# Rework of the edge loop's pipeline: leaky ReLU split across ScalarE and TensorE, the gathered-row add moved to VectorE, TensorE and ScalarE steps reordered

A Trainium2 kernel in raw Bass, reviewed for correctness before it was run.

## The reference

~~~python
import numpy as np
import jax
import jax.numpy as jnp
def _softmax(x, axis=-1):
    return jax.nn.softmax(x, axis=axis)
def _gelu(x):
    return jax.nn.gelu(x, approximate=True)
def _silu(x):
    return jax.nn.silu(x)
def _sigmoid(x):
    return jax.nn.sigmoid(x)
def _layernorm(x, axis=-1, eps=1e-05):
    m = jnp.mean(x, axis=axis, keepdims=True)
    v = jnp.var(x, axis=axis, keepdims=True)
    return (x - m) / jnp.sqrt(v + eps)
def _scatter_add(tgt, idx, src, axis=0):
    return tgt.at[idx].add(src)
def _segment_sum(src, seg, n):
    return jax.ops.segment_sum(src, seg, n)
kernel_name = 'mk_gnn_resnorm_d1_gnn_r8_120e50'
def setup_inputs(seed: int=0):
    np.random.seed(seed)
    _w = jnp.asarray
    def _rec_inputs():
        import jax
        import jax.numpy as jnp
        _gk = jax.random.key(seed)
        x = -0.000202 + 1 * jax.random.normal(jax.random.fold_in(_gk, 1), (6250, 128), jnp.float32)
        src = jax.random.randint(jax.random.fold_in(_gk, 2), (100000,), 0, 6250, jnp.int32)
        dst = jnp.minimum((6250 * jax.random.uniform(jax.random.fold_in(_gk, 3), (100000,)) ** 2.0).astype(jnp.int32), 49999)
        _o = jnp.argsort(dst, stable=True)
        src = src[_o]
        dst = dst[_o]
        edge_attr_128 = -8.16379e-05 + 0.999858 * jax.random.normal(jax.random.fold_in(_gk, 12), (100000, 128), jnp.float32)
        return (x, src, dst, edge_attr_128)
    x, src, dst, edge_attr_128 = _rec_inputs()
    def _L0_gnn_setup():
        import jax, jax.numpy as jnp
        import numpy as np
        N, E, D = (6250, 100000, 128)
        SLOPE = 0.2
        key = jax.random.key(seed)
        ks = jax.random.split(key, 8)
        x = jax.random.normal(ks[0], (N, D), dtype=jnp.float32)
        alpha = jax.random.normal(ks[1], (E, D), dtype=jnp.float32)
        Wl = jax.random.normal(ks[2], (D, D), dtype=jnp.float32) / np.sqrt(D).astype(np.float32)
        bl = jax.random.normal(ks[3], (D,), dtype=jnp.float32) * 0.01
        Wr = jax.random.normal(ks[4], (D, D), dtype=jnp.float32) / np.sqrt(D).astype(np.float32)
        br = jax.random.normal(ks[5], (D,), dtype=jnp.float32) * 0.01
        src = jax.random.randint(ks[6], (E,), 0, N, dtype=jnp.int64)
        dst = jax.random.randint(ks[7], (E,), 0, N, dtype=jnp.int64)
        return {'x': x, 'alpha': alpha, 'Wl': Wl, 'bl': bl, 'Wr': Wr, 'br': br, 'src': src, 'dst': dst}
    _L0_gnn_all = _L0_gnn_setup()
    _L0_gnn_in = {k: v for k, v in _L0_gnn_all.items() if k in ('Wl', 'bl', 'Wr', 'br')}
    del _L0_gnn_all
    return {'x': x, 'src': src, 'dst': dst, 'edge_attr_128': edge_attr_128, 'L0_gnn_Wl': _L0_gnn_in['Wl'], 'L0_gnn_bl': _L0_gnn_in['bl'], 'L0_gnn_Wr': _L0_gnn_in['Wr'], 'L0_gnn_br': _L0_gnn_in['br']}
def reference(x, src, dst, edge_attr_128, L0_gnn_Wl, L0_gnn_bl, L0_gnn_Wr, L0_gnn_br):
    import jax
    import jax.numpy as jnp
    def _L0_gnn_ref(x, alpha, Wl, bl, Wr, br, src, dst):
        import jax, jax.numpy as jnp
        import numpy as np
        N, E, D = (6250, 100000, 128)
        SLOPE = 0.2
        n_nodes = x.shape[0]
        hl = x @ Wl.T + bl
        hr = x @ Wr.T + br
        s = (jnp.take(hl, src, axis=0) + jnp.take(hr, dst, axis=0)) * alpha
        s = jnp.where(s >= 0, s, SLOPE * s)
        smax = jax.ops.segment_max(s, dst, num_segments=n_nodes)
        e = jnp.exp(s - jnp.take(smax, dst, axis=0))
        denom = jax.ops.segment_sum(e, dst, num_segments=n_nodes)
        att = e / jnp.take(denom, dst, axis=0)
        msg = jnp.take(x, src, axis=0) * att
        return jax.ops.segment_sum(msg, dst, num_segments=n_nodes)
    x = _layernorm(x + _L0_gnn_ref(x, edge_attr_128, L0_gnn_Wl, L0_gnn_bl, L0_gnn_Wr, L0_gnn_br, src, dst), axis=-1)
    return x
_drawn_inputs = setup_inputs
def setup_inputs(seed=0):
    import zlib
    import numpy as np
    out = dict(_drawn_inputs(seed))
    spreads = {}
    factors = {'L0_gnn_bl': 8.0, 'L0_gnn_br': 8.0}
    for name, (base, spread) in spreads.items():
        noise = np.random.default_rng([zlib.crc32(name.encode()), seed]).standard_normal(out[name].shape)
        drawn = base * np.exp(spread * noise) if base else spread * noise
        out[name] = jnp.asarray(drawn.astype(out[name].dtype))
    for name, factor in factors.items():
        out[name] = (out[name] * factor).astype(out[name].dtype)
    return out
~~~

## The kernel before

This version passed the check below.

Parts that the change does not touch are left out, as marked.

~~~python
def build_gnn_layer(nc, x, src, dst, edge_attr, w_left, b_left, w_right, b_right, out):
    from contextlib import ExitStack
    import concourse.bass as bass
    from concourse import mybir
    f32, i32, bf16 = mybir.dt.float32, mybir.dt.int32, mybir.dt.bfloat16
    ALU = mybir.AluOpType
    ACT = mybir.ActivationFunctionType
    EngineType = mybir.EngineType
    P = 128
    N, D = x.shape
    E = src.shape[0]
    BLOCKS = -(-N // P)
    ROWS_LAST = N - (BLOCKS - 1) * P
    WIDE = 4
    CHUNKS = -(-E // (8 * P)) * 8
    SHORT = CHUNKS * P - E
    CR, SR = CHUNKS // 8, SHORT // 8
    SPLIT = SHORT * (P - 1)
    PAIRS = CHUNKS + BLOCKS - 1
    STEPS = PAIRS // WIDE
    PR = PAIRS // 8
    GE = WIDE * P
    ROW = 2 * D
    SLOTS = 8
    ATTRS = 5
    LINES = 5
    EDGES = 8
    FIRST = 6
    LEAD = 5
    FRONT = 16
    BIG = 1.0e38
    SLOPE = 0.2
    EPS = 1.0e-5
    TINY = 1.0e-15
    FAR = 16384.0
    CW = 2 * P + 1
    CH = 7
    QUAD = 4
    EARLY = 3
    SHARED = 8
    MOST = 4
    QUADS = -(-BLOCKS // QUAD)
    ACC = (BLOCKS + WIDE - 1) * P
    SPARE = ACC
    RECIP = [STEPS - 7, STEPS - 5, STEPS - 4, STEPS - 3, STEPS - 2, STEPS - 1, STEPS]
    READY = [(CH * (c + 1) + CHUNKS - 2) // WIDE for c in range(CH)]
# ... lines 47 to 49 left out
    rows_dram = nc.dram_tensor("gather_rows", [N, ROW], f32, kind="Internal").ap()
    chunk_dram = nc.dram_tensor("chunk_rows", [CHUNKS, CW], i32, kind="Internal").ap()
    line_dram = nc.dram_tensor("step_lines", [STEPS, 5 * GE], bf16, kind="Internal").ap()
    ctx = ExitStack()
    with ctx:
        def sb(name, shape, dt=f32):
            return ctx.enter_context(nc.sbuf_tensor(name, shape, dt))
        def pb(name, shape=(P, 512), dt=f32):
            return ctx.enter_context(nc.psum_tensor(name, list(shape), dt))
        def sem(name):
            return ctx.enter_context(nc.semaphore(name))
# ... lines 61 to 66 left out
        x_all, left_all = table[:, :, 0:D], table[:, :, D:ROW]
        attr = sb("attr", [P, ATTRS, WIDE, D])
        line = sb("line", [P, LINES, GE + 2], bf16)
        edge = sb("edge", [P, EDGES, GE], bf16)
        nodeT = sb("nodeT", [P, P], bf16)
        xg = sb("xg", [P, SLOTS, WIDE, ROW])
        srcT = sb("srcT", [P, PAIRS], i32)
        onehot = sb("onehot", [P, 3, WIDE, P])
        onehotT = sb("onehotT", [P, 2, WIDE * P], bf16)
        v = sb("v", [P, WIDE * D])
        s = sb("s", [P, 2, WIDE, D])
        B = sb("B", [P, 3, GE])
        z = sb("z", [P, 2, GE])
        gap = sb("gap", [P, 2])
        factor = sb("factor", [P, 2])
        had = sb("had", [P, 2, 1])
        ex = sb("ex", [P, 2, 2, WIDE, D])
        step_t = sb("step_t", [P, STEPS * 4], i32)
        step_pe = sb("step_pe", [33, STEPS + 4, 8], i32)
        ident = sb("ident", [P, P])
# ... lines 87 to 121 left out
        hits = xg_f[0:CR, 3072:3072 + PAIRS].bitcast(bf16).rearrange("p (a k) -> p a k", a=2)
        pair_i = attr_f[0:PR, 0:8 * CW].bitcast(i32).rearrange("p (t c) -> p t c", t=8)
        dst_f = flat(ex[:, 0, :, :, :])[0:PR, :].rearrange("p (t e) -> p t e", t=8)
        dst_rows = xg_f[0:CR, 6656:7680].bitcast(i32).rearrange("p (j e) -> p j e", j=8)
        prev_dst = dst_rows[:, :, 0]
        src_f = xg_f[0:PR, 2048:3072].rearrange("p (t e) -> p t e", t=8)
        lines = xg_f[0:PR, 5120:5120 + 5 * GE].bitcast(bf16).rearrange("p (s h e) -> p s h e", s=2, h=5)
        diff = onehot[0:PR, 0:2, :, :].rearrange("p a i n -> p (a i) n")
        rel2 = B[0:PR, 0:2, :].rearrange("p a e -> p (a e)").rearrange("p (t e) -> p t e", t=8)
        sq = s[0:PR, :, :, :].rearrange("p a i d -> p a (i d)")
        halves = lambda a: a.rearrange("p (s j) e -> p s (j e)", s=2)
        y = attr_f[:, 0:2 * CH * D].rearrange("p (c b d) -> p c b d", c=2, b=CH)
        ps_u = [pb("ps_u0"), pb("ps_u1")]
        ps_sT = pb("ps_sT")
        ps_q = pb("ps_q")
        ps_z = pb("ps_z")
        ps_w = pb("ps_w", (P, 2, 512))
        ps_F = pb("ps_F")
        ps_x = [ps_z, ps_F]
# ... lines 141 to 148 left out
        c_set = sem("c_set"); c_id = sem("c_id"); c_iota = sem("c_iota"); c_done = sem("c_done"); node_ok = sem("node_ok"); p_in = sem("p_in"); none_ok = sem("none_ok")
        w_in_s = sem("w_in_s"); b_in_s = sem("b_in_s"); x_in = [sem(f"x_in{i}") for i in range(CH)]
        chunks_out = sem("chunks_out"); hits_ok = sem("hits_ok");
        col_ps = sem("col_ps"); at_ok = sem("at_ok"); pair_in = sem("pair_in"); srcf_ok = sem("srcf_ok")
        rel_ok = sem("rel_ok"); sq_ok = sem("sq_ok"); high_ok = sem("high_ok"); t_ps = sem("t_ps"); src_sb = sem("src_sb"); lines_ok = sem("lines_ok")
        lines_out = sem("lines_out"); more_out = sem("more_out"); step_ok = sem("step_ok"); step_in = sem("step_in")
        right_ps = sem("right_ps"); r_ok = sem("r_ok"); rv_ok = sem("rv_ok"); zero_ok = sem("zero_ok"); edge_set = sem("edge_set"); wT_ps = sem("wT_ps"); wT_sb = sem("wT_sb")
        xT_ps = sem("xT_ps"); xT_sb = sem("xT_sb"); h_ps = sem("h_ps"); left_ok = sem("left_ok"); high_r = sem("high_r"); mid_ps = sem("mid_ps"); mid_r = sem("mid_r"); low_ps = sem("low_ps"); bias_ok = sem("bias_ok"); edge_ok = sem("edge_ok");
        rows_out = [sem(f"rows_out{i}") for i in range(QUADS)]; dv = sem("dv"); const_ok = sem("const_ok")
        spare_ok = sem("spare_ok")
        attr_in = [sem(f"attr_in{i}") for i in range(ATTRS)]
        line_in = [sem(f"line_in{i}") for i in range(LINES)]
        edge_in = [sem(f"edge_in{i}") for i in range(EDGES)]
        rows_in = [sem(f"rows_in{i}") for i in range(SLOTS)]
        q_ps = sem("q_ps"); qT_ps = sem("qT_ps"); oh_ok = sem("oh_ok"); ohT_ok = sem("ohT_ok")
        u_ps = sem("u_ps"); v_ok = sem("v_ok"); s_ok = sem("s_ok"); sT_ps = sem("sT_ps")
        F_ok = sem("F_ok"); B_ok = sem("B_ok"); z_ok = sem("z_ok"); gap_ok = sem("gap_ok"); fixed = sem("fixed"); had_ok = sem("had_ok")
        z_ps = sem("z_ps"); e_ok = sem("e_ok"); e2_ok = sem("e2_ok"); factor_ok = sem("factor_ok"); msg_ok = sem("msg_ok")
        sums_ps = sem("sums_ps"); kept = sem("kept"); rest_ok = sem("rest_ok")
        xf_in = [sem(f"xf_in{i}") for i in range(CH)]
        ratio_ok = sem("ratio_ok"); recip_ok = sem("recip_ok"); near_ok = sem("near_ok"); log_ok = sem("log_ok"); yv_ok = sem("yv_ok"); o_ps = sem("o_ps"); shift_ok = sem("shift_ok")
        stats_ok = sem("stats_ok"); rstd_ok = sem("rstd_ok"); y_ok = sem("y_ok"); var_ok = sem("var_ok"); logs_ok = sem("logs_ok")
        out_s = [sem("out_s0"), sem("out_s1")]
        xf = [xg[:, c, :, :].rearrange("p i d -> p (i d)")[:, 0:CH * D]
              .rearrange("p (b d) -> p b d", b=CH) for c in range(CH)]
        SURE = "the tables are counted on the chip from dst, whose values are nodes"
# ... lines 175 to 179 left out
        LAST = (SPARE, BLOCKS * P, P, BLOCKS * P)
        def has(k):
            return 0 <= k < STEPS
        block = ctx.enter_context(nc.Block())
        @block.sync
        def _(sp):
            sp.dma_start(w_in[:, 0, :], w_left).then_inc(w_in_s, 16)
            sp.dma_start(w_in[:, 1, :], w_right).then_inc(w_in_s, 16)
            for c in range(CH):
# ... lines 189 to 197 left out
                if c == 0:
                    for h, b_in in ((0, b_left), (1, b_right)):
                        sp.dma_start(bias[:, h, :], b_in.rearrange("(a n) -> a n", a=1).broadcast_to([P, D])).then_inc(b_in_s, 16)
                if c == 1:
                    sp.dma_start(chunk_dram[0:SHORT, 0:P], bass.AP(src.tensor, 0, [[P - 1, SHORT], [1, P]])).then_inc(chunks_out, 16)
                    sp.dma_start(chunk_dram[SHORT:CHUNKS, 0:P], src[SPLIT:E].rearrange("(c e) -> c e", e=P)).then_inc(chunks_out, 16)
                    sp.dma_start(chunk_dram[1:SHORT, P:CW], bass.AP(dst.tensor, P - 2, [[P - 1, SHORT - 1], [1, P + 1]]))\
# ... lines 205 to 223 left out
            sp.wait_ge(zero_ok, 1)
            sp.dma_start(step_pe[32:33, 0:STEPS, 0:4].rearrange("a (p s) c -> a p s c", s=2), step_i[:, 1, :, :]).then_inc(step_in, 16)
            sp.dma_start(step_pe[32:33, 4:STEPS + 4, 4:8].rearrange("a (p s) c -> a p s c", s=2), step_i[:, 2, :, :])\
                .then_inc(step_in, 16)
            sp.wait_ge(step_in, 64)
            def attr_of(k):
                first = regs(EngineType.SP, step_t[0:1, 4 * k:4 * k + 4], (E - P,) * 4)
                if k >= ATTRS:
                    sp.wait_ge(v_ok, k - ATTRS + 1)
                for i in range(WIDE):
                    sp.dma_start(attr[:, k % ATTRS, i, :], edge_attr[bass.ds(first[i], P), :])\
                        .then_inc(attr_in[k % ATTRS], 16)
            def edge_of(k):
                if k >= EDGES:
                    sp.wait_ge(q_ps, k - EDGES + 1)
                    sp.wait_ge(qT_ps, k - EDGES + 1)
                if k < FIRST:
                    sp.dma_start(edge[2:6, k, :], lines[k // 2:k // 2 + 1, k % 2, 1:5, :]).then_inc(edge_in[k], 16)
                else:
                    sp.dma_start(edge[2:6, k % EDGES, :], line_dram[k:k + 1, GE:5 * GE].rearrange("a (r e) -> (a r) e", r=4))\
                        .then_inc(edge_in[k % EDGES], 16)
            def line_of(k):
                if k >= LINES:
                    sp.wait_ge(B_ok, k - LINES + 1)
                sp.dma_start(line[:, k % LINES, 0:GE], line_dram[k:k + 1, 0:GE].broadcast_to([P, GE]))\
                    .then_inc(line_in[k % LINES], 16)
# ... lines 250 to 258 left out
            sp.dma_start(line_dram[2 * FRONT:STEPS].rearrange("(p s) c -> p (s c)", s=2),
                         lines[FRONT:PR].rearrange("p s h e -> p (s h e)")).then_inc(more_out, 16)
            attr_of(2)
            sp.wait_ge(lines_out, 16)
# ... lines 263 to 270 left out
            for c in range(CH):
                b0, b1 = c * CH, min((c + 1) * CH, BLOCKS - 1)
                sp.wait_ge(msg_ok, STEPS - SLOTS + 1 + c)
                if c == CH - 1:
                    sp.dma_start(xf[c][0:ROWS_LAST, CH - 1, :], x[(BLOCKS - 1) * P:N, :]).then_inc(xf_in[c], 16)
# ... lines 276 to 289 left out
        def _(pool):
            nc.gpsimd.memset(ident[:, :], 0.0).then_inc(c_id, 1)
            nc.gpsimd.iota(iota_i, [[1, 8], [8, PR]], base=0, channel_multiplier=0).then_inc(c_iota, 1)
            nc.gpsimd.iota(eight_i[:, :], [[1, 8]], base=0, channel_multiplier=8).then_inc(c_iota, 1)
# ... lines 294 to 304 left out
            G = nc.gpsimd
# ... lines 306 to 330 left out
            for k in range(STEPS):
# ... lines 332 to 338 left out
                if k >= SLOTS:
                    pool.wait_ge(msg_ok, k - SLOTS + 1)
                for i in range(WIDE):
                    pool.indirect_dma_start(
                        out=xg[:, k % SLOTS, i, :], out_offset=None, in_=rows_dram,
                        in_offset=bass.IndirectOffsetOnAxis(ap=srcT[:, k * WIDE + i:k * WIDE + i + 1], axis=0),
                    ).then_inc(rows_in[k % SLOTS], 16)
            for c in range(CH):
                cols = slice(c * CH * P, (c + 1) * CH * P)
                pool.wait_ge(recip_ok, c + 1)
                G.tensor_tensor(acc[:, 1, cols], acc[:, 1, cols], recip[:, cols], ALU.mult).then_inc(near_ok, 1)
                G.tensor_tensor(acc[:, 0, cols], acc[:, 0, cols], recip[:, cols], ALU.mult).then_inc(near_ok, 1)
        @block.tensor
        def _(pe):
# ... lines 353 to 355 left out
            for h in range(2):
                nc.tensor.transpose(ps_wT[:, h * D:(h + 1) * D], w_in[:, h, :], ident[:, :]).then_inc(wT_ps, 1)
            def flip(q):
                blocks = range(q * QUAD, min((q + 1) * QUAD, BLOCKS))
# ... lines 360 to 363 left out
                for b in blocks:
                    last = nc.tensor.transpose(ps_x[q % 2][:, (b % QUAD) * P:(b % QUAD + 1) * P],
                                               x_all[:, b, :], ident[:, :])
                last.then_inc(xT_ps, 1)
            def left(q):
                pe.wait_ge(xT_sb, q + 1)
# ... lines 370 to 372 left out
                for i in range(n):
                    last = nc.tensor.matmul(ps_left[q % 2][:, i * D:(i + 1) * D], xT_all[:, q * QUAD + i, :],
                                            wT[:, 0:D], start=(i == 0), stop=(i == n - 1), skip_group_check=True)
                last.then_inc(h_ps, 1)
            def right_of(q):
                if q == 1:
# ... lines 379 to 386 left out
                for i in range(n):
                    last = nc.tensor.matmul(ps_right[q % 4][:, i * D:(i + 1) * D], xT_all[:, q * QUAD + i, :],
                                            wT[:, D:2 * D], start=(i == 0), stop=False, skip_group_check=True)
                last.then_inc(right_ps, 1)
            def less(q, h):
                if h == 0:
# ... lines 393 to 396 left out
                nc.tensor.matmul(ps_right[q % 4][:, 0:n * D], minus_b[:, :], right[:, q * QUAD:q * QUAD + n, h, :],
                                 start=False, stop=(h == 1), skip_group_check=True).then_inc(mid_ps if h == 0 else low_ps, 1)
            def rights(t):
                if t < QUADS:
# ... lines 401 to 405 left out
            def across(tile, t0, bank):
                for t in range(4):
                    last = nc.tensor.transpose(bank[:, t * PR:(t + 1) * PR], tile[:, t0 + t, :], ident[0:PR, 0:PR])
                last.then_inc(t_ps, 1)
            flip(0)
            flip(1)
            pe.wait_ge(wT_sb, 1)
            for q in range(QUADS):
# ... lines 414 to 416 left out
                if q == 2:
                    pe.wait_ge(hits_ok, 8)
                    for t in range(8):
                        last = nc.tensor.matmul(ps_col[0:PR, t:t + 1], hits[:, 1, t * PR:(t + 1) * PR], ones_b[0:CR, 0:1],
                                                start=(t == 0), stop=(t == 7), skip_group_check=True)
                    last.then_inc(col_ps, 1)
            pe.wait_ge(xT_sb, QUADS)
            pe.wait_ge(srcf_ok, 1)
# ... lines 425 to 435 left out
            pe.wait_ge(src_sb, 2)
            pe.wait_ge(spare_ok, 1)
            pe.wait_ge(step_in, 64)
            pe.wait_ge(c_set, 2)
            def opening(c):
                pe.wait_ge(xf_in[c], 16 + 16 * (c == CH - 1))
                if c == 0:
                    pe.wait_ge(v_ok, STEPS)
                if c == 1:
                    pe.wait_ge(z_ok, STEPS)
                    pe.wait_ge(oh_ok, STEPS)
                if c == 2:
                    pe.wait_ge(msg_ok, STEPS)
                if c == 3:
                    pe.wait_ge(kept, STEPS)
                if c >= 4:
                    pe.wait_ge(y_ok, c - 3)
# ... lines 453 to 455 left out
            def products(c):
                pe.wait_ge(ratio_ok, c + 1)
                for bank, b0, n in zip(ps_y[c % 4], (0, QUAD), (QUAD, CH - QUAD)):
                    for i in range(n):
                        at = (c * CH + b0 + i) * P
                        last = nc.tensor.matmul(bank[:, i * D:(i + 1) * D], acc[:, 1, at:at + P],
                                                minus[:, :], start=False, stop=(i == n - 1))
                last.then_inc(o_ps, 1)
            def body(k):
                if has(k + 1):
                    pe.wait_ge(s_ok, k + 2)
                    if k >= 0:
                        pe.wait_ge(z_ok, k + 1)
                    for i in range(WIDE):
                        last = nc.tensor.transpose(ps_sT[:, i * P:(i + 1) * P], s[:, (k + 1) % 2, i, :], ident[:, :])
                    last.then_inc(sT_ps, 1)
                if has(k + 3) or has(k - 1):
                    numbers = regs(EngineType.PE, step_pe[32:33, k + 3, :], (BLOCKS - 1,) * 4 + ((WIDE - 1) * P,) * 4)
                    at, place = numbers[0:4], numbers[4:8]
                if has(k):
                    j = k % EDGES
                    pe.wait_ge(ohT_ok, min(k + 4, STEPS))
                    if k >= 1 and not has(k + 3):
                        pe.wait_ge(oh_ok, k)
                    for i in range(WIDE):
                        last = nc.tensor.matmul(ps_q[:, i * P:(i + 1) * P], edge[:, j, i * P:(i + 1) * P], node[:, :],
                                                start=(i == 0), stop=(i == WIDE - 1), skip_group_check=True)
                    last.then_inc(q_ps, 1)
                if has(k):
                    pe.wait_ge(z_ok, k + 1)
                    if k >= 1:
                        pe.wait_ge(msg_ok, k)
                    for i in range(WIDE):
                        last = nc.tensor.transpose(ps_z[:, i * D:(i + 1) * D], z[:, k % 2, i * P:(i + 1) * P], ident[:, :])
                    last.then_inc(z_ps, 1)
                if has(k + 3):
                    u, j = ps_u[(k + 3) % 2], (k + 3) % SLOTS
                    if k >= -1:
                        pe.wait_ge(v_ok, k + 2)
                    pe.wait_ge(rows_in[j], 64 * ((k + 3) // SLOTS + 1))
                    nc.tensor.matmul(u[:, :], ident[:, :], xg[:, j, :, D:ROW], start=True, stop=False)
                    pe.wait_ge(ohT_ok, k + 4)
                    for i in range(WIDE):
                        for h in range(3):
                            last = nc.tensor.matmul(u[:, i * D:(i + 1) * D], onehotT[:, (k + 3) % 2, i * P:(i + 1) * P],
                                                    right[:, bass.ds(at[i], 1), h, :].rearrange("p a d -> p (a d)"),
                                                    start=False, stop=(i == WIDE - 1 and h == 2))
                    last.then_inc(u_ps, 1)
                if has(k + 4):
                    j = (k + 4) % EDGES
                    pe.wait_ge(edge_in[j], 16 * ((k + 4) // EDGES + 1))
                    if k >= 0:
                        pe.wait_ge(oh_ok, k + 1)
                    elif k >= -3:
                        pe.wait_ge(ohT_ok, k + 4)
                    nc.tensor.matmul(ps_q[:, :], nodeT[:, :], edge[:, j, :], start=True, stop=True).then_inc(qT_ps, 1)
                if has(k - 1):
                    if k == STEPS:
                        opening(1)
                        products(0)
                    pe.wait_ge(oh_ok, k)
                    pe.wait_ge(msg_ok, k)
                    if k >= 2:
                        pe.wait_ge(kept, k - 1)
                    for c in range(2):
                        for i in range(WIDE):
                            columns = ps_w[:, c, 0:P] if i == 0 else ps_w[:, c, bass.ds(place[i], P)]
                            last = nc.tensor.matmul(columns, ex[:, (k - 1) % 2, c, i, :], onehot[:, (k - 1) % 3, i, :],
                                                    start=(i == 0), stop=(i == WIDE - 1), skip_group_check=True)
                    last.then_inc(sums_ps, 1)
                if k == STEPS - 2:
                    opening(0)
            for k in range(-4, STEPS + 1):
                body(k)
            products(1)
            for c in range(2, CH):
                opening(c)
                products(c)
        @block.scalar
        def _(act):
            for r0, r1 in ((1, 33), (33, SR)):
# ... lines 537 to 580 left out
            act.wait_ge(rel_ok, 1)
            nc.scalar.activation(lines[:, :, 1, :], halves(rel2), ACT.Copy, scale=-2.0).then_inc(high_ok, 1)
            act.wait_ge(sq_ok, 1)
            nc.scalar.activation(lines[:, :, 2, :], sq, ACT.Copy).then_inc(high_ok, 1)
            for t in range(6, QUADS + 1):
                pieces(t)
            places = {}
            def body(k):
                if has(k):
                    places[k] = regs(EngineType.Activation, step_t[96:97, 4 * k:4 * k + 4], LAST)
                if has(k):
                    act.wait_ge(z_ps, k + 1)
                    if k >= 2:
                        act.wait_ge(sums_ps, k - 1)
                    nc.scalar.activation(ex[:, k % 2, 0, :, :].rearrange("p i d -> p (i d)"), ps_z[:, :], ACT.Exp)\
                        .then_inc(e_ok, 1)
                    act.wait_ge(B_ok, k + 1)
                    if k >= 2:
                        act.wait_ge(factor_ok, k - 1)
                    nc.scalar.activation(gap[:, k % 2:k % 2 + 1], B[:, (k - 1) % 3, GE - 1:GE], ACT.Relu,
                                         bias=B[:, k % 3, 0:1], scale=-1.0).then_inc(gap_ok, 1)
                    act.wait_ge(e_ok, k + 1)
                    nc.scalar.activation(ps_z[:, :], ps_z[:, :], ACT.Exp).then_inc(e2_ok, 1)
                if has(k + 4):
                    act.wait_ge(qT_ps, k + 5)
                    if k >= -2:
                        act.wait_ge(u_ps, k + 3)
                    nc.scalar.activation(onehotT[:, (k + 4) % 2, :], ps_q[:, :], ACT.Relu, bias=ones[:, 0:1], scale=-1.0)\
                        .then_inc(ohT_ok, 1)
                if has(k - 1):
                    col, new, at, rest = places[k - 1]
                    act.wait_ge(sums_ps, k)
                    act.wait_ge(had_ok, k)
                    for c in range(2):
                        nc.scalar.activation(ps_w[:, c, bass.ds(at, 1)], ps_w[:, c, bass.ds(at, 1)], ACT.Identity,
                                             bias=had[:, c, :]).then_inc(fixed, 1)
                if has(k + 1):
                    act.wait_ge(q_ps, k + 2)
                    if k >= 2:
                        act.wait_ge(sums_ps, k - 1)
                    nc.scalar.activation(onehot[:, (k + 1) % 3, :, :].rearrange("p i n -> p (i n)"), ps_q[:, :], ACT.Relu,
                                         bias=ones[:, 0:1], scale=-1.0).then_inc(oh_ok, 1)
                if has(k - 1):
                    act.wait_ge(fixed, 2 * k)
                    nc.scalar.activation(acc[:, :, bass.ds(rest, (WIDE - 1) * P)], ps_w[:, :, P:WIDE * P], ACT.Copy)\
                        .then_inc(rest_ok, 1)
                    act.wait_ge(rest_ok, k)
                    nc.scalar.activation(acc[:, :, bass.ds(new, P)], ps_w[:, :, bass.ds(at, P)], ACT.Copy).then_inc(kept, 1)
                if has(k):
                    act.wait_ge(gap_ok, k + 1)
                    if k >= 2:
# ... lines 632 to 638 left out
                    nc.scalar.activation(had[:, :, :], acc[:, :, bass.ds(places[k][0], 1)], ACT.Identity,
                                         scale=factor[:, k % 2:k % 2 + 1]).then_inc(had_ok, 1)
            def recips(c):
                cols = slice(c * CH * P, (c + 1) * CH * P)
                nc.scalar.activation(recip[:, cols], acc[:, 0, cols], ACT.Ln, bias=tiny[:, 0:1]).then_inc(log_ok, 1)
                act.wait_ge(log_ok, c + 1)
                nc.scalar.activation(recip[:, cols], recip[:, cols], ACT.Exp, scale=-1.0).then_inc(recip_ok, 1)
            act.wait_ge(step_in, 64)
            act.wait_ge(const_ok, 1)
            act.wait_ge(spare_ok, 1)
            for q in range(QUADS):
                act.wait_ge(rows_out[q], 16)
            for k in range(-4, STEPS + 1):
                body(k)
                for c in range(CH):
                    if RECIP[c] == k:
                        act.wait_ge(u_ps, min(k + 2, STEPS))
                        act.wait_ge(kept, k)
                        recips(c)
            for c in range(CH):
                act.wait_ge(var_ok, c + 1)
                if c >= 2:
                    act.wait_ge(shift_ok, c - 1)
                nc.scalar.activation(logs[:, c % 2, :], mv[:, c % 2, :, 1], ACT.Ln, bias=eps[:, 0:1]).then_inc(logs_ok, 1)
                act.wait_ge(logs_ok, c + 1)
                if c >= 2:
                    act.wait_ge(y_ok, c - 1)
                    act.wait_ge(yv_ok, c - 1)
                nc.scalar.activation(rstd[:, c % 2, :], logs[:, c % 2, :], ACT.Exp, scale=-0.5).then_inc(rstd_ok, 1)
                act.wait_ge(rstd_ok, c + 1)
                act.wait_ge(shift_ok, c + 1)
                if c >= 2:
                    act.wait_ge(out_s[c % 2], 16 * (c // 2))
                for b in range(MOST):
                    last = nc.scalar.activation(y[:, c % 2, b, :], ps_y[c % 4][b // QUAD][:, (b % QUAD) * D:(b % QUAD + 1) * D],
                                                ACT.Identity, bias=shift[:, c % 2, b:b + 1], scale=rstd[:, c % 2, b:b + 1])
                last.then_inc(y_ok, 1)
        @block.vector
        def _(dve):
# ... lines 678 to 682 left out
            V = nc.vector
# ... lines 684 to 699 left out
            def left(q):
                n = min(QUAD, BLOCKS - q * QUAD)
                dve.wait_ge(h_ps, q + 1)
                if q == 0:
                    dve.wait_ge(b_in_s, 32)
                    V.tensor_tensor(both[:, 0, :], bias[:, 0, :], bias[:, 1, :], ALU.add).then_inc(bias_ok, 1)
                    dve.wait_ge(bias_ok, 1)
                V.tensor_tensor(left_all[:, q * QUAD:q * QUAD + n, :], ps_left[q % 2][:, 0:n * D].rearrange("p (i d) -> p i d", i=n),
                                both[:, :, :].broadcast_to([P, n, D]), ALU.add).then_inc(left_ok, 1)
            dve.wait_ge(p_in, 80)
            block_of(small[0:CR, 0, :], small_i, prev_dst, CR)
            chained(V.tensor_tensor(small[0:CR, 1, :], eight_f[0:CR, :], small[0:CR, 0, :], ALU.add))
            for j in range(8):
                if j == 0:
                    V.tensor_scalar(hits[:, 0, :], iota_f[0:CR, :], small[0:CR, 1, 0:1], None, ALU.is_ge).then_inc(hits_ok, 1)
                else:
                    dve.wait_ge(hits_ok, j)
                    V.scalar_tensor_tensor(out=hits[:, j % 2, :], in0=iota_f[0:CR, :], scalar=small[0:CR, 1, j:j + 1],
                                           in1=hits[:, (j - 1) % 2, :], op0=ALU.is_ge, op1=ALU.add).then_inc(hits_ok, 1)
                if j in (3, 6):
                    left(j // 4)
# ... lines 721 to 736 left out
            for q in range(3, QUADS):
                left(q)
                if q == 5:
                    V.memset(step_pe[32:33, 0:4, 4:8], 0)
                    V.memset(step_pe[32:33, STEPS:STEPS + 4, 0:4], 0).then_inc(zero_ok, 1)
            chained(V.memset(lines[:, :, 4, :], 0.0))
            V.tensor_copy(lines[:, :, 4, :].rearrange("p s (j e) -> p s j e", j=4)[:, :, :, P - 1], two(row(7))).then_inc(lines_ok, 1)
# ... lines 744 to 749 left out
            for h in range(2):
                dve.wait_ge(t_ps, 1 + h)
                V.tensor_copy(srcT[:, :].rearrange("e (p t) -> e p t", t=8)[:, :, 4 * h:4 * h + 4],
                              ps_t[h][:, 0:4 * PR].rearrange("e (t p) -> e p t", t=4)).then_inc(src_sb, 1)
            V.tensor_tensor(row(10), dst_f[:, :, 0], row(8), ALU.not_equal)
            chained(V.tensor_tensor(row(9), row(9), chunk, ALU.add))
# ... lines 756 to 770 left out
            chained(V.tensor_tensor(rel2, dst_f, first128[:, :, None].broadcast_to([PR, 8, P]), ALU.subtract))
            V.tensor_scalar(rel2, rel2, -1.0, float(P), ALU.max, ALU.min).then_inc(rel_ok, 1)
            dve.wait_ge(rel_ok, 1)
            V.tensor_tensor(sq, halves(rel2), halves(rel2), ALU.mult).then_inc(sq_ok, 1)
            V.tensor_scalar(lines[:, :, 0, :], halves(diff), -BIG, None, ALU.mult).then_inc(lines_ok, 1)
            dve.wait_ge(high_ok, 2)
            V.tensor_tensor(lines[:, :, 3, :], sq, lines[:, :, 2, :], ALU.subtract).then_inc(lines_ok, 1)
            for q in range(SHARED, QUADS):
                n = min(QUAD, BLOCKS - q * QUAD)
# ... lines 780 to 784 left out
            for q in range(QUADS):
                dve.wait_ge(rows_out[q], 16)
            V.memset(acc[:, :, SPARE:SPARE + 4], 0.0).then_inc(spare_ok, 1)
            dve.wait_ge(spare_ok, 1)
            def ratio(c):
                cols = slice(c * CH * P, (c + 1) * CH * P)
                dve.wait_ge(near_ok, 2 * c + 2)
                V.scalar_tensor_tensor(out=acc[:, 1, cols], in0=acc[:, 0, cols], scalar=-2.0, in1=acc[:, 1, cols],
                                       op0=ALU.add, op1=ALU.mult).then_inc(ratio_ok, 1)
            def body(k):
                if has(k):
                    dve.wait_ge(line_in[k % LINES], 16 * (k // LINES + 1))
                    dve.wait_ge(sT_ps, k + 1)
                    if k >= 1:
                        dve.wait_ge(B_ok, k)
                    V.tensor_tensor_scan(ps_F[:, :], line[:, k % LINES, 0:GE], ps_sT[:, :],
                                         B[:, (k - 1) % 3, GE - 1:GE], ALU.add, ALU.max).then_inc(F_ok, 1)
                if has(k + 1):
                    dve.wait_ge(v_ok, k + 2)
                    V.scalar_tensor_tensor(out=s[:, (k + 1) % 2, :, :].rearrange("p i d -> p (i d)"),
                                           in0=v[:, :], scalar=SLOPE, in1=v[:, :],
                                           op0=ALU.mult, op1=ALU.max).then_inc(s_ok, 1)
                if has(k):
                    dve.wait_ge(F_ok, k + 1)
                    if k >= 2:
                        dve.wait_ge(gap_ok, k - 1)
                    V.tensor_tensor_scan(B[:, k % 3, ::-1], line[:, k % LINES, GE:0:-1], ps_F[:, ::-1], -BIG,
                                         ALU.add, ALU.max).then_inc(B_ok, 1)
                    dve.wait_ge(B_ok, k + 1)
                    if k >= 2:
                        dve.wait_ge(z_ps, k - 1)
                    V.tensor_tensor(z[:, k % 2, :], ps_sT[:, :], B[:, k % 3, :], ALU.subtract).then_inc(z_ok, 1)
                if has(k - 1):
                    if k == STEPS:
                        for c in range(EARLY):
                            ratio(c)
                    dve.wait_ge(e2_ok, k)
                    if k >= 3:
                        dve.wait_ge(sums_ps, k - 2)
                    V.tensor_tensor(ex[:, (k - 1) % 2, 1, :, :], ps_z[:, :].rearrange("p (i d) -> p i d", i=WIDE),
                                    xg[:, (k - 1) % SLOTS, :, 0:D], ALU.mult).then_inc(msg_ok, 1)
                if has(k + 2):
                    j = (k + 2) % ATTRS
                    dve.wait_ge(attr_in[j], 64 * ((k + 2) // ATTRS + 1))
                    dve.wait_ge(u_ps, k + 3)
                    if k >= -1:
                        dve.wait_ge(s_ok, k + 2)
                    V.tensor_tensor(v[:, :], ps_u[(k + 2) % 2][:, :], attr[:, j, :, :].rearrange("p i d -> p (i d)"),
                                    ALU.mult).then_inc(v_ok, 1)
            for k in range(-2, STEPS + 1):
                body(k)
            def shifted(c):
                dve.wait_ge(rstd_ok, c + 1)
                if c >= 2:
                    dve.wait_ge(y_ok, c - 1)
                    dve.wait_ge(yv_ok, c - 1)
                V.scalar_tensor_tensor(out=shift[:, c % 2, :], in0=mv[:, c % 2, :, 0], scalar=-1.0,
                                       in1=rstd[:, c % 2, :], op0=ALU.mult, op1=ALU.mult).then_inc(shift_ok, 1)
            def some(c):
                dve.wait_ge(shift_ok, c + 1)
                if c >= 2:
                    dve.wait_ge(out_s[c % 2], 16 * (c // 2))
                for b in range(MOST, CH):
                    last = V.tensor_scalar(y[:, c % 2, b, :], ps_y[c % 4][b // QUAD][:, (b % QUAD) * D:(b % QUAD + 1) * D],
                                           rstd[:, c % 2, b:b + 1], shift[:, c % 2, b:b + 1], ALU.mult, ALU.add)
                last.then_inc(yv_ok, 1)
            for c in range(CH):
                dve.wait_ge(o_ps, c + 1)
                if c >= 1:
                    dve.wait_ge(var_ok, c)
                for b in range(CH):
                    last = V.bn_stats(stats[:, b, :], ps_y[c % 4][b // QUAD][:, (b % QUAD) * D:(b % QUAD + 1) * D])
                last.then_inc(stats_ok, 1)
                if c + EARLY < CH:
                    ratio(c + EARLY)
# ... lines 860 to 865 left out
                for b in range(CH):
                    last = V.bn_aggr(mv[:, c % 2, b, :], stats[:, b, :])
                last.then_inc(var_ok, 1)
                if c >= 1:
                    some(c - 1)
            shifted(CH - 1)
            some(CH - 1)
_OUTS = [((6250, 128), "float32")]
def kernel(x, src, dst, edge_attr_128, L0_gnn_Wl, L0_gnn_bl, L0_gnn_Wr, L0_gnn_br):
# ... lines 875 to 882 left out
    args = [nc.dram_tensor(n, a.shape, mybir.dt.from_np(a.dtype), kind="ExternalInput").ap()
            for n, a in arrays.items()]
    out = nc.dram_tensor("out", (6250, 128), mybir.dt.float32, kind="ExternalOutput").ap()
# ... lines 886 to 889 left out
~~~

## The change

The change takes work off the busy engines in the per-step loop. The leaky ReLU is no longer a VectorE pass. ScalarE computes `lift = Relu(-0.8 v)`, and TensorE transposes `v` and `lift` into the same PSUM bank, where they add up to the leaky value. The gathered left rows are added to `ps_u` by VectorE in place instead of by an fp32 identity matmul. The step order on TensorE, ScalarE and VectorE is rearranged so that the transposes of `z` start earlier and the one-hot work overlaps the rest.

~~~diff
--- before.py
+++ after.py
@@ -72,10 +72,10 @@
         xg = sb("xg", [P, SLOTS, WIDE, ROW])
         srcT = sb("srcT", [P, PAIRS], i32)
         onehot = sb("onehot", [P, 3, WIDE, P])
         onehotT = sb("onehotT", [P, 2, WIDE * P], bf16)
-        v = sb("v", [P, WIDE * D])
-        s = sb("s", [P, 2, WIDE, D])
+        v = sb("v", [P, 2, WIDE, D])
+        lift = sb("lift", [P, WIDE, D])
         B = sb("B", [P, 3, GE])
         z = sb("z", [P, 2, GE])
         gap = sb("gap", [P, 2])
         factor = sb("factor", [P, 2])
@@ -127,9 +127,9 @@
         src_f = xg_f[0:PR, 2048:3072].rearrange("p (t e) -> p t e", t=8)
         lines = xg_f[0:PR, 5120:5120 + 5 * GE].bitcast(bf16).rearrange("p (s h e) -> p s h e", s=2, h=5)
         diff = onehot[0:PR, 0:2, :, :].rearrange("p a i n -> p (a i) n")
         rel2 = B[0:PR, 0:2, :].rearrange("p a e -> p (a e)").rearrange("p (t e) -> p t e", t=8)
-        sq = s[0:PR, :, :, :].rearrange("p a i d -> p a (i d)")
+        sq = v[0:PR, :, :, :].rearrange("p a i d -> p a (i d)")
         halves = lambda a: a.rearrange("p (s j) e -> p s (j e)", s=2)
         y = attr_f[:, 0:2 * CH * D].rearrange("p (c b d) -> p c b d", c=2, b=CH)
         ps_u = [pb("ps_u0"), pb("ps_u1")]
         ps_sT = pb("ps_sT")
@@ -154,15 +154,15 @@
         lines_out = sem("lines_out"); more_out = sem("more_out"); step_ok = sem("step_ok"); step_in = sem("step_in")
         right_ps = sem("right_ps"); r_ok = sem("r_ok"); rv_ok = sem("rv_ok"); zero_ok = sem("zero_ok"); edge_set = sem("edge_set"); wT_ps = sem("wT_ps"); wT_sb = sem("wT_sb")
         xT_ps = sem("xT_ps"); xT_sb = sem("xT_sb"); h_ps = sem("h_ps"); left_ok = sem("left_ok"); high_r = sem("high_r"); mid_ps = sem("mid_ps"); mid_r = sem("mid_r"); low_ps = sem("low_ps"); bias_ok = sem("bias_ok"); edge_ok = sem("edge_ok");
         rows_out = [sem(f"rows_out{i}") for i in range(QUADS)]; dv = sem("dv"); const_ok = sem("const_ok")
-        spare_ok = sem("spare_ok")
+        spare_ok = sem("spare_ok"); h_ok = sem("h_ok")
         attr_in = [sem(f"attr_in{i}") for i in range(ATTRS)]
         line_in = [sem(f"line_in{i}") for i in range(LINES)]
         edge_in = [sem(f"edge_in{i}") for i in range(EDGES)]
         rows_in = [sem(f"rows_in{i}") for i in range(SLOTS)]
         q_ps = sem("q_ps"); qT_ps = sem("qT_ps"); oh_ok = sem("oh_ok"); ohT_ok = sem("ohT_ok")
-        u_ps = sem("u_ps"); v_ok = sem("v_ok"); s_ok = sem("s_ok"); sT_ps = sem("sT_ps")
+        u_ps = sem("u_ps"); v_ok = sem("v_ok"); lift_ok = sem("lift_ok"); sT_ps = sem("sT_ps")
         F_ok = sem("F_ok"); B_ok = sem("B_ok"); z_ok = sem("z_ok"); gap_ok = sem("gap_ok"); fixed = sem("fixed"); had_ok = sem("had_ok")
         z_ps = sem("z_ps"); e_ok = sem("e_ok"); e2_ok = sem("e2_ok"); factor_ok = sem("factor_ok"); msg_ok = sem("msg_ok")
         sums_ps = sem("sums_ps"); kept = sem("kept"); rest_ok = sem("rest_ok")
         xf_in = [sem(f"xf_in{i}") for i in range(CH)]
@@ -462,14 +462,25 @@
                                                 minus[:, :], start=False, stop=(i == n - 1))
                 last.then_inc(o_ps, 1)
             def body(k):
                 if has(k + 1):
-                    pe.wait_ge(s_ok, k + 2)
+                    pe.wait_ge(v_ok, k + 2)
                     if k >= 0:
                         pe.wait_ge(z_ok, k + 1)
+                    for h, part in ((0, v[:, (k + 1) % 2, :, :]), (1, lift)):
+                        if h == 1:
+                            pe.wait_ge(lift_ok, k + 2)
+                        for i in range(WIDE):
+                            last = nc.tensor.matmul(ps_sT[:, i * P:(i + 1) * P], part[:, i, :], ident[:, :],
+                                                    start=(h == 0 and i == 0), stop=(h == 1 and i == WIDE - 1),
+                                                    is_transpose=True, skip_group_check=True)
+                    last.then_inc(sT_ps, 1)
+                if has(k):
+                    if k >= 1:
+                        pe.wait_ge(msg_ok, k)
                     for i in range(WIDE):
-                        last = nc.tensor.transpose(ps_sT[:, i * P:(i + 1) * P], s[:, (k + 1) % 2, i, :], ident[:, :])
-                    last.then_inc(sT_ps, 1)
+                        last = nc.tensor.transpose(ps_z[:, i * D:(i + 1) * D], z[:, k % 2, i * P:(i + 1) * P], ident[:, :])
+                    last.then_inc(z_ps, 1)
                 if has(k + 3) or has(k - 1):
                     numbers = regs(EngineType.PE, step_pe[32:33, k + 3, :], (BLOCKS - 1,) * 4 + ((WIDE - 1) * P,) * 4)
                     at, place = numbers[0:4], numbers[4:8]
                 if has(k):
@@ -480,36 +491,22 @@
                     for i in range(WIDE):
                         last = nc.tensor.matmul(ps_q[:, i * P:(i + 1) * P], edge[:, j, i * P:(i + 1) * P], node[:, :],
                                                 start=(i == 0), stop=(i == WIDE - 1), skip_group_check=True)
                     last.then_inc(q_ps, 1)
-                if has(k):
-                    pe.wait_ge(z_ok, k + 1)
-                    if k >= 1:
-                        pe.wait_ge(msg_ok, k)
-                    for i in range(WIDE):
-                        last = nc.tensor.transpose(ps_z[:, i * D:(i + 1) * D], z[:, k % 2, i * P:(i + 1) * P], ident[:, :])
-                    last.then_inc(z_ps, 1)
                 if has(k + 3):
-                    u, j = ps_u[(k + 3) % 2], (k + 3) % SLOTS
+                    u = ps_u[(k + 3) % 2]
                     if k >= -1:
                         pe.wait_ge(v_ok, k + 2)
-                    pe.wait_ge(rows_in[j], 64 * ((k + 3) // SLOTS + 1))
-                    nc.tensor.matmul(u[:, :], ident[:, :], xg[:, j, :, D:ROW], start=True, stop=False)
                     pe.wait_ge(ohT_ok, k + 4)
                     for i in range(WIDE):
                         for h in range(3):
                             last = nc.tensor.matmul(u[:, i * D:(i + 1) * D], onehotT[:, (k + 3) % 2, i * P:(i + 1) * P],
                                                     right[:, bass.ds(at[i], 1), h, :].rearrange("p a d -> p (a d)"),
-                                                    start=False, stop=(i == WIDE - 1 and h == 2))
+                                                    start=(i == 0 and h == 0), stop=(i == WIDE - 1 and h == 2),
+                                                    skip_group_check=True)
                     last.then_inc(u_ps, 1)
-                if has(k + 4):
-                    j = (k + 4) % EDGES
-                    pe.wait_ge(edge_in[j], 16 * ((k + 4) // EDGES + 1))
-                    if k >= 0:
-                        pe.wait_ge(oh_ok, k + 1)
-                    elif k >= -3:
-                        pe.wait_ge(ohT_ok, k + 4)
-                    nc.tensor.matmul(ps_q[:, :], nodeT[:, :], edge[:, j, :], start=True, stop=True).then_inc(qT_ps, 1)
+                if k == STEPS - 1:
+                    opening(0)
                 if has(k - 1):
                     if k == STEPS:
                         opening(1)
                         products(0)
@@ -522,10 +519,16 @@
                             columns = ps_w[:, c, 0:P] if i == 0 else ps_w[:, c, bass.ds(place[i], P)]
                             last = nc.tensor.matmul(columns, ex[:, (k - 1) % 2, c, i, :], onehot[:, (k - 1) % 3, i, :],
                                                     start=(i == 0), stop=(i == WIDE - 1), skip_group_check=True)
                     last.then_inc(sums_ps, 1)
-                if k == STEPS - 2:
-                    opening(0)
+                if has(k + 4):
+                    j = (k + 4) % EDGES
+                    pe.wait_ge(edge_in[j], 16 * ((k + 4) // EDGES + 1))
+                    if k >= 0:
+                        pe.wait_ge(oh_ok, k + 1)
+                    elif k >= -3:
+                        pe.wait_ge(ohT_ok, k + 4)
+                    nc.tensor.matmul(ps_q[:, :], nodeT[:, :], edge[:, j, :], start=True, stop=True).then_inc(qT_ps, 1)
             for k in range(-4, STEPS + 1):
                 body(k)
             products(1)
             for c in range(2, CH):
@@ -600,27 +603,32 @@
                     nc.scalar.activation(gap[:, k % 2:k % 2 + 1], B[:, (k - 1) % 3, GE - 1:GE], ACT.Relu,
                                          bias=B[:, k % 3, 0:1], scale=-1.0).then_inc(gap_ok, 1)
                     act.wait_ge(e_ok, k + 1)
                     nc.scalar.activation(ps_z[:, :], ps_z[:, :], ACT.Exp).then_inc(e2_ok, 1)
-                if has(k + 4):
-                    act.wait_ge(qT_ps, k + 5)
-                    if k >= -2:
-                        act.wait_ge(u_ps, k + 3)
-                    nc.scalar.activation(onehotT[:, (k + 4) % 2, :], ps_q[:, :], ACT.Relu, bias=ones[:, 0:1], scale=-1.0)\
-                        .then_inc(ohT_ok, 1)
+                    act.wait_ge(q_ps, k + 1)
+                    if k >= 3:
+                        act.wait_ge(sums_ps, k - 2)
+                    nc.scalar.activation(onehot[:, k % 3, :, :].rearrange("p i n -> p (i n)"), ps_q[:, :], ACT.Relu,
+                                         bias=ones[:, 0:1], scale=-1.0).then_inc(oh_ok, 1)
+                if has(k + 2):
+                    act.wait_ge(v_ok, k + 3)
+                    if k >= -1:
+                        act.wait_ge(sT_ps, k + 2)
+                    nc.scalar.activation(lift[:, :, :].rearrange("p i d -> p (i d)"),
+                                         v[:, (k + 2) % 2, :, :].rearrange("p i d -> p (i d)"), ACT.Relu, scale=SLOPE - 1.0)                        .then_inc(lift_ok, 1)
                 if has(k - 1):
                     col, new, at, rest = places[k - 1]
                     act.wait_ge(sums_ps, k)
                     act.wait_ge(had_ok, k)
                     for c in range(2):
                         nc.scalar.activation(ps_w[:, c, bass.ds(at, 1)], ps_w[:, c, bass.ds(at, 1)], ACT.Identity,
                                              bias=had[:, c, :]).then_inc(fixed, 1)
-                if has(k + 1):
-                    act.wait_ge(q_ps, k + 2)
-                    if k >= 2:
-                        act.wait_ge(sums_ps, k - 1)
-                    nc.scalar.activation(onehot[:, (k + 1) % 3, :, :].rearrange("p i n -> p (i n)"), ps_q[:, :], ACT.Relu,
-                                         bias=ones[:, 0:1], scale=-1.0).then_inc(oh_ok, 1)
+                if has(k + 4):
+                    act.wait_ge(qT_ps, k + 5)
+                    if k >= -2:
+                        act.wait_ge(u_ps, k + 3)
+                    nc.scalar.activation(onehotT[:, (k + 4) % 2, :], ps_q[:, :], ACT.Relu, bias=ones[:, 0:1], scale=-1.0)\
+                        .then_inc(ohT_ok, 1)
                 if has(k - 1):
                     act.wait_ge(fixed, 2 * k)
                     nc.scalar.activation(acc[:, :, bass.ds(rest, (WIDE - 1) * P)], ps_w[:, :, P:WIDE * P], ACT.Copy)\
                         .then_inc(rest_ok, 1)
@@ -798,23 +806,13 @@
                     if k >= 1:
                         dve.wait_ge(B_ok, k)
                     V.tensor_tensor_scan(ps_F[:, :], line[:, k % LINES, 0:GE], ps_sT[:, :],
                                          B[:, (k - 1) % 3, GE - 1:GE], ALU.add, ALU.max).then_inc(F_ok, 1)
-                if has(k + 1):
-                    dve.wait_ge(v_ok, k + 2)
-                    V.scalar_tensor_tensor(out=s[:, (k + 1) % 2, :, :].rearrange("p i d -> p (i d)"),
-                                           in0=v[:, :], scalar=SLOPE, in1=v[:, :],
-                                           op0=ALU.mult, op1=ALU.max).then_inc(s_ok, 1)
-                if has(k):
                     dve.wait_ge(F_ok, k + 1)
                     if k >= 2:
                         dve.wait_ge(gap_ok, k - 1)
                     V.tensor_tensor_scan(B[:, k % 3, ::-1], line[:, k % LINES, GE:0:-1], ps_F[:, ::-1], -BIG,
                                          ALU.add, ALU.max).then_inc(B_ok, 1)
-                    dve.wait_ge(B_ok, k + 1)
-                    if k >= 2:
-                        dve.wait_ge(z_ps, k - 1)
-                    V.tensor_tensor(z[:, k % 2, :], ps_sT[:, :], B[:, k % 3, :], ALU.subtract).then_inc(z_ok, 1)
                 if has(k - 1):
                     if k == STEPS:
                         for c in range(EARLY):
                             ratio(c)
@@ -823,15 +821,26 @@
                         dve.wait_ge(sums_ps, k - 2)
                     V.tensor_tensor(ex[:, (k - 1) % 2, 1, :, :], ps_z[:, :].rearrange("p (i d) -> p i d", i=WIDE),
                                     xg[:, (k - 1) % SLOTS, :, 0:D], ALU.mult).then_inc(msg_ok, 1)
                 if has(k + 2):
+                    u, j = ps_u[k % 2], (k + 2) % SLOTS
+                    dve.wait_ge(rows_in[j], 64 * ((k + 2) // SLOTS + 1))
+                    dve.wait_ge(u_ps, k + 3)
+                    V.tensor_tensor(u[:, :].rearrange("p (i d) -> p i d", i=WIDE), u[:, :].rearrange("p (i d) -> p i d", i=WIDE),
+                                    xg[:, j, :, D:ROW], ALU.add).then_inc(h_ok, 1)
+                if has(k):
+                    dve.wait_ge(B_ok, k + 1)
+                    if k >= 2:
+                        dve.wait_ge(z_ps, k - 1)
+                    V.tensor_tensor(z[:, k % 2, :], ps_sT[:, :], B[:, k % 3, :], ALU.subtract).then_inc(z_ok, 1)
+                if has(k + 2):
                     j = (k + 2) % ATTRS
                     dve.wait_ge(attr_in[j], 64 * ((k + 2) // ATTRS + 1))
-                    dve.wait_ge(u_ps, k + 3)
-                    if k >= -1:
-                        dve.wait_ge(s_ok, k + 2)
-                    V.tensor_tensor(v[:, :], ps_u[(k + 2) % 2][:, :], attr[:, j, :, :].rearrange("p i d -> p (i d)"),
-                                    ALU.mult).then_inc(v_ok, 1)
+                    dve.wait_ge(h_ok, k + 3)
+                    if k >= 0:
+                        dve.wait_ge(sT_ps, k + 1)
+                    V.tensor_tensor(v[:, k % 2, :, :].rearrange("p i d -> p (i d)"), u[:, :],
+                                    attr[:, j, :, :].rearrange("p i d -> p (i d)"), ALU.mult).then_inc(v_ok, 1)
             for k in range(-2, STEPS + 1):
                 body(k)
             def shifted(c):
                 dve.wait_ge(rstd_ok, c + 1)
~~~

## The check

The check is the build for the chip, then a run in the instruction-level simulator with its race detector on. The run must end, and the outputs must be finite and agree with the reference within bounds. The ways it can end:

A. it passes
B. a data race: two accesses to the same memory (SBUF, PSUM or DRAM) that nothing orders, a PSUM bank conflict among them
C. a semaphore race: a wait that different increments can meet, or an increment or clear that is not ordered with a wait and can change what the wait sees
D. deadlock or hang: instructions wait on each other for ever, whether the build finds the cycle, the simulator stops, or the run times out
E. NaN or inf turns up in an output or on the way
F. wrong values: finite, but they differ from the reference by more than the check allows
G. a read of memory that was never written or still holds another tile's data, or an access out of bounds
H. the build refuses the kernel: no space, an operand or instruction that the hardware rules do not allow, or a check of the builder such as low-precision accumulation
I. the chip stops the program with an error

## The review, before the run

Sizes: E=100000 gives CHUNKS=784. BLOCKS=49, PAIRS=832, STEPS=208. PE and ACT run k from -4 to 208, DVE from -2 to 208.

**`z` (DVE writes, PE reads): least trusted.**
- The old transpose block had its own `pe.wait_ge(z_ok, k + 1)`. The new block under `if has(k):` waits only on `msg_ok, k`.
- It relies on the `z_ok, k + 1` wait in the block above, but that block sits under `if has(k + 1):`.
- For k=0..206 the wait runs and covers the transposes.
- At k=207, `has(208)` is false, so the wait is skipped. The next PE instructions are `pe.wait_ge(msg_ok, 207)` and the four transposes of `z[:, 1, :]`.
- In DVE's body(207), `msg(206)` raises `msg_ok` to 207. Only afterwards does DVE issue `V.tensor_tensor(z[:, k % 2, :], ps_sT...)`, which raises `z_ok` to 208. The `has(k + 2)` work between them is absent.
- PE is therefore released just before DVE writes that same buffer. The last `z_ok` PE has seen is 207.
- The reverse order is not enforced either. DVE's z(207) waits for `z_ps` 206, which is the transposes of z(205).
- The read and the write of `z[:, 1, :]` are unordered. Without a detector, PE would read z(205) or a mixture. The `z_ok, STEPS` wait in `opening(1)` comes at k=208, too late.

**`ps_sT`.** Before step k+1's transposes, `z_ok` k+1 covers both the F scan and the subtract of step k. The bank has one start, at h=0, i=0. Blocks 1..3 overwrite on clear bits and the `lift` pass adds on set bits. The Trainium skill's PSUM page excludes accumulation only for 1- and 2-byte transposes; these are fp32. How the builder and simulator treat an accumulating `is_transpose` is a smaller doubt.

**`v`, two slots.** D5 writes v(k+2) after `sT_ps` k+1. That follows the transposes of v(k), and through `lift_ok` it also follows ScalarE's read. Safe. The `sq` alias has the same shape as before, and `high_ok` 2 orders ScalarE's read of it.

**`lift`, one slot.** ScalarE writes lift(k+2) after `sT_ps` k+2, so lift(k+1) has been consumed. Safe.

**`ps_u`.** DVE's in-place add waits for `u_ps` k+3 and the multiply waits for `h_ok` k+3. PE reuses the bank after `v_ok` of the step two earlier. Each DVE instruction has one PSUM input. Safe.

**`xg`.** The left-row read waits for `rows_in[j]`. It precedes `msg` of that step, which releases the slot to the gather. The counts are 64 per use. Safe.

**`ps_q`.** q(k) waits for `ohT_ok` k+4. At the tail, k≥205, it waits for `oh_ok` k. qT(k+4) waits for `oh_ok` k+1, or `ohT_ok` k+4 in the prologue. Safe.

**`onehot` and `onehotT`.** oh(k) waits for `sums_ps` k-2 with three slots. ohT(k+4) waits for `u_ps` k+3 with two slots. Safe.

**`ps_z`.** z transposes wait for `msg_ok` k, after the second exp and its reader. Safe.

**Deadlock.**
- From k=-4, qT(0), ohT(0), u(0), v(0), lift(0) and sT(0) chain without a cycle.
- In steady state, PE k needs z(k) and lift(k+1). Those need only PE k-1 and ACT k-1.
- P6's `oh_ok` k+1 needs q(k), which PE issues earlier in the same trip.
- `opening(0)` at k=207 needs only `v_ok` 208 and `xf_in[0]`, both available.

**Numerics.** For negative v, v + 0.8|v| = 0.2v to a few fp32 ulps. For positive v, `lift` is 0.

The race at k=207 has no closing wait and lies on a path that always executes.

Chances: A 4%, B 86%, C 1%, D 1%, E 1%, F 3%, G 1%, H 3%, I 0%.

Forecast: B.

## The result

The version failed with a data race.

~~~text
RaceCondition: Single-core race (core 0)
READ(z) without proper synchronization with prior op WRITE(z) which is DVE instruction #1332, but this READ is only synchronized with DVE instructions through #1331.
Prior Instruction I-63452 : DVE TensorTensor wait:S[z_ps]>=206 out=[dt.float32@z_set+512:[[1024, 128], [1, 512]]] in=[dt.float32@ps_sT_set:[[512, 128], [1, 512]], dt.float32@B_set:[[1536, 128], [1, 512]]] op=AluOpType.subtract  update:S[z_ok]++1
Current Instruction I-45590 :  PE Matmult wait:S[msg_ok]>=207 out=[dt.float32@ps_z_set:[[512, 128], [1, 128]]] in=[dt.float32@ident_set:[[128, 128], [1, 128]], dt.float32@z_set+512:[[1024, 128], [1, 128]]] start_tensor_calc=True stop_tensor_calc=True is_transpose=True tile_size=(128, 128) tile_position=(0, 0) 
~~~

## The repair

A later version passed the same check. Against the failing version:

~~~diff
--- before.py
+++ after.py
@@ -469,18 +469,19 @@
                     for h, part in ((0, v[:, (k + 1) % 2, :, :]), (1, lift)):
                         if h == 1:
                             pe.wait_ge(lift_ok, k + 2)
                         for i in range(WIDE):
                             last = nc.tensor.matmul(ps_sT[:, i * P:(i + 1) * P], part[:, i, :], ident[:, :],
                                                     start=(h == 0 and i == 0), stop=(h == 1 and i == WIDE - 1),
                                                     is_transpose=True, skip_group_check=True)
                     last.then_inc(sT_ps, 1)
                 if has(k):
+                    pe.wait_ge(z_ok, k + 1)
                     if k >= 1:
                         pe.wait_ge(msg_ok, k)
                     for i in range(WIDE):
                         last = nc.tensor.transpose(ps_z[:, i * D:(i + 1) * D], z[:, k % 2, i * P:(i + 1) * P], ident[:, :])
                     last.then_inc(z_ps, 1)
                 if has(k + 3) or has(k - 1):
                     numbers = regs(EngineType.PE, step_pe[32:33, k + 3, :], (BLOCKS - 1,) * 4 + ((WIDE - 1) * P,) * 4)
                     at, place = numbers[0:4], numbers[4:8]
                 if has(k):
~~~

## Why

The fault is in TensorE's `body(k)`, in the moved block that transposes `z`. Before the change that block had its own `pe.wait_ge(z_ok, k + 1)`. After the change it begins:

`if has(k):`
`    if k >= 1:`
`        pe.wait_ge(msg_ok, k)`

The only `z_ok, k + 1` wait left ahead of it belongs to the block above, under `if has(k + 1):`. The two guards differ on one trip that matters.

STEPS is 208. For k = 0 to 206, `has(k + 1)` holds, so PE has already waited for `z_ok` k+1 and the transposes are ordered by program order. At k = 207, `has(208)` is false and the whole block above is skipped, its wait included. The `has(k)` block still runs. PE waits only for `msg_ok` 207 and then reads `z[:, 1, :]`.

On VectorE, body(207) runs in this order:

- the two scans;
- the multiply that raises `msg_ok` to 207;
- nothing from the two `has(k + 2)` blocks, since `has(209)` is false;
- the subtract into `z[:, 1, :]` that raises `z_ok` to 208.

The wait PE performs is thus met by the VectorE instruction immediately before the one it needs.

The message says the same in numbers.

- The read waits for `S[msg_ok]>=207`, so k = 207.
- The write waits for `S[z_ps]>=206`, which is k - 1, so it is the same trip.
- `z_set+512` with GE = 512 is slot 1, which is 207 % 2.
- The read is 128 columns wide at the slot's start, so it is the transpose with i = 0.
- DVE #1331 is the multiply and #1332 is the subtract. PE is ordered through the first and not the second.

The write is named as the prior operation. In this run the simulator had therefore met the write before the read, and the complaint is the missing order, not a value seen to be wrong.

The repair puts `pe.wait_ge(z_ok, k + 1)` back under `if has(k):`. `z_ok` is incremented by the subtract itself, so the read follows the write on every trip. That is a cure, not a silenced check. For k = 0 to 206 the line repeats a wait already made.

It adds no cycle. z(207) needs `B_ok` 208, hence `sT_ps` 208, which PE raises at k = 206. It also needs `z_ps` 206, which PE raises at k = 205. The `msg_ok` wait beside it has another job: it keeps `ps_z` from being overwritten before its reader is done.

The repaired version differs by that one line and passed. The transposing matmuls that add `lift` onto `v`, the in-place add into `ps_u`, the two-slot `v` and the moved one-hot steps have nothing to do with this failure.

The evidence does not settle what PE would have read without the detector, nor how far the output would have moved.

## On a chip

Yes, it could do harm: TensorE and VectorE would touch `z[:, 1, :]` on the last step with nothing between them, and the transposes could pick up the values of step 205 or a mixture, giving wrong exponentials for the last four pairs. This rests on the code and on the Trainium skill's architecture overview, which calls unsynchronised access by two engines to the same memory a real hazard. Whether the timing on a chip would lose the race is not run.

## The review in hindsight

The review was right. The deciding step was to compare the guards of the two blocks and evaluate them at the last trip: "At k=207, `has(208)` is false, so the wait is skipped." It then followed VectorE's body(207) to show that `msg_ok` 207 comes just before the subtract. That matches the tool's #1331 and #1332, the semaphore values and the slot.

One sentence says too much: "Without a detector, PE would read z(205) or a mixture." That depends on when TensorE arrives. After the `z` transposes its trip 206 still has the `ps_q` and `ps_w` matmuls to run, which may hold it back, and the message lists the write as the prior operation. "Could read" is all the code supports.

The doubt left on the accumulating `is_transpose` was fair. The repaired version keeps those lines and passed the check.

## What to carry to other kernels

When a block is moved behind another block's wait, compare the guards of the two blocks over the whole loop, and evaluate them at the first and last trips of the pipeline. A wait under `has(k + 1)` does not protect a block under `has(k)` on the final step. A wait on a different semaphore of the same producer engine orders the consumer only through the instruction that increments it, and the needed write may be the very next one. Keeping the consumer's own wait beside its read costs a repeated wait on most trips, and that wait is made on every trip on which the read runs.
